# A change to a kernel

A Trainium2 kernel in raw Bass. Each change is traced through the code before it is run; then its result is given, and at the end why.

## The inputs

From the reference program:

~~~python
kernel_name = 'mk_prb_d1_jaxref_r4_78d7f6'
_drawn_inputs = setup_inputs
def setup_inputs(seed: int=0):
    np.random.seed(seed)
    _w = jnp.asarray
    def _L0_attn_setup():
        import jax, jax.numpy as jnp
        import numpy as np
        D_MODEL = 256
        D_STATE = 16
        D_CONV = 4
        EXPAND = 2
        D_INNER = D_MODEL * EXPAND
        B_SZ = 2
        SEQ = 1024
        key = jax.random.key(seed)
        ks = jax.random.split(key, 11)
        rn = lambda i, shape, scale=1.0: jax.random.normal(ks[i], shape, jnp.float32) * scale
        return {'x': rn(0, (B_SZ, SEQ, D_MODEL)), 'W_in': rn(1, (D_MODEL, D_INNER), D_MODEL ** (-0.5)), 'b_in': rn(2, (D_INNER,), 0.01), 'conv_w': rn(3, (D_INNER, 1, D_CONV), 0.1), 'conv_b': rn(4, (D_INNER,), 0.01), 'A': rn(5, (D_STATE, D_STATE), 0.1), 'Bp': rn(6, (D_STATE,)), 'Cp': rn(7, (D_STATE,)), 'Dp': rn(8, (1,)), 'W_out': rn(9, (D_INNER, D_MODEL), D_INNER ** (-0.5)), 'b_out': rn(10, (D_MODEL,), 0.01)}
    _L0_attn_in = _L0_attn_setup()
    def _L0_ffn_setup():
        import jax, jax.numpy as jnp
        import numpy as np
        NUM_HEADS = 16
        TOP_K = 2
        key = jax.random.key(seed)
        ks = jax.random.split(key, 5)
        B, S, D, E = (4, 512, 256, 8)
        scale = 0.02
        return {'x': jax.random.normal(ks[0], (B, S, D), dtype=jnp.float32), 'W_qkv': jax.random.normal(ks[1], (D, 3 * D), dtype=jnp.float32) * scale, 'b_qkv': jnp.zeros((3 * D,), dtype=jnp.float32), 'W_gate': jax.random.normal(ks[2], (D, E), dtype=jnp.float32) * scale, 'b_gate': jnp.zeros((E,), dtype=jnp.float32), 'W_experts': jax.random.normal(ks[3], (E, D, D), dtype=jnp.float32) * scale, 'b_experts': jnp.zeros((E, D), dtype=jnp.float32)}
    _L0_ffn_in = _L0_ffn_setup()
    _d = {'L0_attn_x': _L0_attn_in['x'], 'L0_attn_W_in': _L0_attn_in['W_in'], 'L0_attn_b_in': _L0_attn_in['b_in'], 'L0_attn_conv_w': _L0_attn_in['conv_w'], 'L0_attn_conv_b': _L0_attn_in['conv_b'], 'L0_attn_A': _L0_attn_in['A'], 'L0_attn_Bp': _L0_attn_in['Bp'], 'L0_attn_Cp': _L0_attn_in['Cp'], 'L0_attn_Dp': _L0_attn_in['Dp'], 'L0_attn_W_out': _L0_attn_in['W_out'], 'L0_attn_b_out': _L0_attn_in['b_out'], 'L0_ffn_W_qkv': _L0_ffn_in['W_qkv'], 'L0_ffn_b_qkv': _L0_ffn_in['b_qkv'], 'L0_ffn_W_gate': _L0_ffn_in['W_gate'], 'L0_ffn_b_gate': _L0_ffn_in['b_gate'], 'L0_ffn_W_experts': _L0_ffn_in['W_experts'], 'L0_ffn_b_experts': _L0_ffn_in['b_experts']}
    _x0 = _d['L0_attn_x']
    _d['L0_attn_x'] = jax.random.normal(jax.random.fold_in(jax.random.key(seed), 1), (8, 512, 256), dtype=_x0.dtype)
    del _x0
    return _d
def setup_inputs(seed=0):
    import zlib
    import numpy as np
    out = dict(_drawn_inputs(seed))
    spreads = {'L0_ffn_b_qkv': (0.0, 0.1),
     'L0_ffn_b_gate': (0.0, 0.273),
     'L0_ffn_b_experts': (0.0, 0.361)}
    factors = {'L0_attn_b_in': 8.0, 'L0_attn_b_out': 6.082, 'L0_ffn_W_qkv': 4.433}
    for name, (base, spread) in spreads.items():
        noise = np.random.default_rng([zlib.crc32(name.encode()), seed]).standard_normal(out[name].shape)
        drawn = base * np.exp(spread * noise) if base else spread * noise
        out[name] = jnp.asarray(drawn.astype(out[name].dtype))
    for name, factor in factors.items():
        out[name] = (out[name] * factor).astype(out[name].dtype)
    return out
~~~

## The kernel

This version passes the check below. Parts that the changes do not touch are left out, as marked.

~~~python
from contextlib import ExitStack
import concourse.bass as bass
from concourse import mybir
F32 = mybir.dt.float32
F32R = mybir.dt.float32r
ALU = mybir.AluOpType
ACT = mybir.ActivationFunctionType
AX = mybir.AxisListType
NB = 8
S = 512
D = 256
NG = 4 * NB
# ... lines 13 to 20 stand in the diff
    def name(self, key, sem, value):
        assert key not in self.at, key
        self.at[key] = (sem, value)
class Queue:
    def __init__(self, marks, sem):
        self.marks, self.sem, self.count, self.ops = marks, sem, 0, []
    def do(self, fn, needs=(), tell=None):
        if tell is not None:
            self.count += 1
            self.marks.name(tell, self.sem, self.count)
        self.ops.append((fn, list(needs), self.sem if tell is not None else None, 1))
    def dma(self, fn, needs, tell, sem, counts):
        counts[sem.name] = counts.get(sem.name, 0) + 16
        self.marks.name(tell, sem, counts[sem.name])
        self.ops.append((fn, list(needs), sem, 16))
    def emit(self, eng):
        seen = {}
        for fn, needs, sem, inc in self.ops:
            most = {}
            for key in needs:
                s, v = self.marks.at[key]
# ... lines 42 to 47 left out
            ins = fn(eng)
            if sem is not None:
                ins.then_inc(sem, inc)
def program(nc, x, wqk, bqk, wvg, bv, bg, win, bin_, cw, cb, A, AT, Bp, Cp, Dp, wout, bout, wexp, bexp, out, kd, rd):
    ctx = ExitStack()
    with ctx:
        def sb(name, shape, dt=F32):
            return ctx.enter_context(nc.sbuf_tensor(name, shape, dt))
# ... lines 56 to 62 stand in the diff
        qkh = sb("qkh", [128, 2, 512], F32R)
        qkl = sb("qkl", [128, 2, 512], F32R)
        wqkh = sb("wqkh", [128, 2, 512], F32R)
        wqkl = sb("wqkl", [128, 2, 512], F32R)
        wvh = sb("wvh", [128, 2, 264], F32R)
        wvl = sb("wvl", [128, 2, 264], F32R)
        winh = sb("winh", [128, 2, 512], F32R)
        winl = sb("winl", [128, 2, 512], F32R)
# ... lines 71 to 76 left out
        Bt = sb("Bt", [128, 4, 512])
        V = sb("V", [128, 2, 4, 16, 17])
        acc = sb("acc", [128, 3, 4, 256])
        xTh = sb("xTh", [128, 2, 512], F32R)
        xTl = sb("xTl", [128, 2, 512], F32R)
        xn = sb("xn", [128, 4, 256])
        xh = sb("xh", [128, 1024], F32R)
        xl = sb("xl", [128, 1024], F32R)
        yh = sb("yh", [128, 2, 512], F32R)
        yl = sb("yl", [128, 2, 512], F32R)
        ys = sb("ys", [128, 2, 512])
# ... lines 88 to 94 stand in the diff
        cpad = sb("cpad", [128, 4, 8])
        cT = sb("cT", [8, 512])
        wr = sb("wr", [128, 8])
        mx = sb("mx", [128, 2, 16])
        mh = sb("mh", [16, 128], F32R)
        ml = sb("ml", [16, 128], F32R)
        st6 = sb("st6", [128, 4, 6])
        mv = sb("mv", [128, 4, 2])
        rs = sb("rs", [128, 4])
        ve = sb("ve", [128, 4])
# ... lines 105 to 119 stand in the diff
        dpc = sb("dpc", [1, 1])
        xhn = xh[:, :].rearrange("p (a c) -> p a c", a=4)
        xln = xl[:, :].rearrange("p (a c) -> p a c", a=4)
        zh = xh[:, :].rearrange("p (a c) -> p a c", a=2)
        zl = xl[:, :].rearrange("p (a c) -> p a c", a=2)
        Rraw = ys[:, :, :].rearrange("p a c -> p (a c)")[:, 0:640]
        onesf = ot[:, 0:128]
        marks = Marks()
        counts = {}
        PE, DV, AC, PO, SP = (Queue(marks, sem(f"s_{n}")) for n in ("pe", "dve", "act", "pool", "sp"))
# ... lines 130 to 136 left out
        def F(ap):
            return ap.bitcast(F32)
        def dma(q, dst, src, needs, tell, s):
            q.dma(lambda e: e.dma_start(dst, src), needs, tell, s, counts)
        def load_x(b, q=SP):
            dma(q, acc[:, b % 3, :, :], x[b].rearrange("(a p) d -> p a d", p=128),
                [("store", b - 3)] if b >= 3 else [[], [("wl", "we2")], [("wl", "out")]][b], ("x", b), s_x[b % 3])
        def kp_rows(w):
            return w.rearrange("(k p) n -> p k n", p=128)
        stages = [
            ("qk", Pt[:, 0:2, :], wqk, wqkh, wqkl, 1.0),
            ("vg", Pt[:, 2:4, :].rearrange("p a c -> p (a c)")[:, 0:528].rearrange("p (k n) -> p k n", k=2),
# ... lines 149 to 155 stand in the diff
            ("we3", xn[:, :, :].rearrange("p a c -> p (a c)").rearrange("p (k n) -> p k n", k=2),
             wexp[:, 1536:2048], weh[:, :, 1536:2048], wel[:, :, 1536:2048], 1.0),
        ]
        load_x(0)
# ... lines 160 to 166 stand in the diff
        for n, (dst, src) in enumerate(small[:5]):
            dma(PO, dst, src, [], ("c", names[n]), s_c[n])
        for n, (key, stg, src, hi, lo, sc) in enumerate(stages[:7]):
            dma(SP if n % 2 == 0 else AC, stg, kp_rows(src), [], ("w", key), s_w[n])
            if n == 1:
                for i in (5, 6, 7):
                    dma(SP, small[i][0], small[i][1], [], ("c", names[i]), s_c[i])
        for i in range(8, 12):
            dma(SP, small[i][0], small[i][1], [], ("c", names[i]), s_c[i])
        dma(SP, be[:, :], bexp, [], ("c", "be"), s_c[12])
        PO.do(lambda e: e.memset(mhalf[:, :], -0.5), [], ("mhalf",))
        PO.do(lambda e: e.memset(ident[:, :], 0.0), [], ("id0",))
        PO.do(lambda e: e.affine_select(out=ident[:, :], in_=ident[:, :], compare_op=ALU.not_equal, fill=1.0,
                                        base=0, pattern=[[-1, 128]], channel_multiplier=1),
              [("id0",)], ("ident",))
        for k in range(8):
            PO.do(lambda e, k=k: e.memset(wr[:, k:k + 1], float(8 - k)), [], ("wr",) if k == 7 else None)
        PO.do(lambda e: e.memset(kp, 0.0), [], ("kp0",))
        PO.do(lambda e: e.memset(onesf, 1.0), [], ("ones",))
        PO.do(lambda e: e.memset(F(qst[64:96, :, :, :]), 0.0), [("ones",)], ("qpad",))
# ... lines 187 to 194 stand in the diff
                  [("w", key)], ("wh", key))
            h = hi[:, :, :] if key[0:2] != "we" else hi
            lw = lo[:, :, :] if key[0:2] != "we" else lo
            if sc != 1.0:
                for a in range(4):
                    eng.do(lambda e, a=a: e.scalar_tensor_tensor(out=lw[:, a, :], in0=stg[:, a, :], scalar=sc,
                                                                 in1=F(h)[:, a, :], op0=ALU.mult,
                                                                 op1=ALU.subtract),
# ... lines 203 to 208 stand in the diff
            DV.do(lambda e: e.bn_aggr(mv[:, a, :], st6[:, a, :]),
                  [("bn", b, a)] + ([("xn", b - 1, a)] if b else []), ("ag", b, a))
            if a == 3:
                DV.do(lambda e: e.tensor_scalar(ve[:, :], mv[:, :, 1], 1e-5, None, ALU.add),
                      [("ag", b, i) for i in range(4)], ("ve", b))
                PO.do(lambda e: e.tensor_tensor(rs[:, :], ve[:, :], mhalf[:, :], ALU.pow),
                      [("ve", b), ("mhalf",)], ("rs", b))
        def ln_norm(b, a):
            xa = acc[:, b % 3, a, :]
            DV.do(lambda e: e.tensor_scalar(xn[:, a, :], xa, mv[:, a, 0:1], rs[:, a:a + 1],
                                            ALU.subtract, ALU.mult),
                  [("rs", b)] + ([("xl", b - 1, a), ("T", b - 1, 1)] if b else []), ("xn", b, a))
            free = [("Y", b - 1, 3)] if b else []
# ... lines 222 to 232 stand in the diff
        def three(P, pairs, tell, needs, start=True, stop=True):
            n = 3 * len(pairs)
            k = 0
            for (lh, ll), (rh, rl) in pairs:
                for u, v in ((lh, rh), (ll, rh), (lh, rl)):
                    PE.do(lambda e, u=u, v=v, k=k: e.matmul(P, u, v, start=(start and k == 0),
                                                            stop=(stop and k == n - 1)),
                          needs if k == 0 else [], tell if k == n - 1 else None)
                    k += 1
        def unit_T(b, f):
            i, P, needs = bank()
            for a in range(4):
                PE.do(lambda e, a=a: e.transpose(P[:, 128 * a:128 * a + 128], xn[:, a, 128 * f:128 * f + 128],
# ... lines 246 to 254 stand in the diff
        def unit_V(b, a):
            i, P, needs = bank()
# ... lines 257 to 311 stand in the diff
            i, P, needs = bank()
            m = 2 * w + half
            cs = slice(128 * m, 128 * m + 128)
            three(P[:, :], [((wqkh[:, f, cs], wqkl[:, f, cs]), (xTh[:, f, :], xTl[:, f, :])) for f in range(2)],
# ... lines 316 to 326 stand in the diff
            fs = slice(128 * f, 128 * f + 128)
            k = 0
            for c, (lo, n, r) in enumerate(((0, 512, 128), (128, 384, 128), (256, 256, 128), (256, 256, 0))):
                for u, v in ((xhn, Rh), (xln, Rh), (xhn, Rl)):
                    PE.do(lambda e, c=c, lo=lo, n=n, r=r, u=u, v=v, k=k: e.matmul(
                        P[:, lo:lo + n], u[:, c, fs], v[:, r:r + n], start=(k == 0), stop=(k == 11)),
                        needs + [("xh", b, 3), ("xl", b, 3), ("Rh",), ("Rl",)] if k == 0 else [],
# ... lines 334 to 347 stand in the diff
            three(P[:, :], [((winh[:, f, ds], winl[:, f, ds]), (zh[:, f, :], zl[:, f, :])) for f in range(2)],
                  ("Y", b, d), needs + [("zh", b, 0), ("zh", b, 1), ("zl", b, 0), ("zl", b, 1),
# ... lines 350 to 369 stand in the diff
            if half == 1:
# ... lines 371 to 378 stand in the diff
            DV.do(lambda e: e.tensor_scalar(bw[:, d, :], cwc[:, d, :], binc[:, d:d + 1], None, ALU.mult),
                  [("c", "cw"), ("c", "bin")], ("bw", d))
            DV.do(lambda e: e.tensor_scalar(Bt[:, d, :], sr, cbc[:, d:d + 1], None, ALU.mult),
                  [("sr",), ("c", "cb"), ("wl", "we0"), ("wl", "we1")], ("B", d, -1))
            for s in range(4):
                DV.do(lambda e, s=s: e.scalar_tensor_tensor(out=Bt[:, d, s:512], in0=sr[:, 0:512 - s],
                                                            scalar=bw[:, d, 3 - s:4 - s], in1=Bt[:, d, s:512],
                                                            op0=ALU.mult, op1=ALU.add),
                      [("bw", d), ("B", d, s - 1)], ("B", d, s) if s < 3 else ("B", d))
        def unit_O(b, half, a2):
            i, P, needs = bank()
            ready = [("yh", 4 * b + 2 * half + k) for k in range(2)] + [("yl", 4 * b + 2 * half + k) for k in range(2)]
            ready += [("wh", "out"), ("wl", "out")]
            for a in (2 * a2, 2 * a2 + 1):
                o = P[:, 256 * (a % 2):256 * (a % 2) + 256]
                ts = slice(128 * a, 128 * a + 128)
                if half == 0:
                    PE.do(lambda e, a=a, o=o: e.matmul(o, cT[:, 128 * a:128 * a + 128], be[:, :],
                                                       start=True, stop=False),
                          needs + [("cT", b), ("c", "be")])
                three(o, [((yh[:, k, ts], yl[:, k, ts]), (wouth[:, 2 * half + k, :], woutl[:, 2 * half + k, :]))
# ... lines 400 to 408 stand in the diff
            return [last.get((b, a), ("ax", b, a))]
        def unit_M(b, n):
            i, P, needs = bank()
            a, e2 = n // 4, n % 4
            ts = slice(128 * a, 128 * a + 128)
            es = slice(512 * e2, 512 * e2 + 512)
# ... lines 415 to 428 stand in the diff
        def krylov(s):
            i, P, needs = bank()
            m = 1 << s
            pw = Pm[:, s % 2, 0:16]
            pt = Pm[:, s % 2, 16:32]
            need = needs + [("pm", s), ("kv", s - 1) if s else ("c", "Bp")]
            PE.do(lambda e: e.matmul(P[0:16, 0:m], pt, V0[:, 0:m], start=True, stop=True), need,
                  ("kx", s) if s == 8 else None)
            if s < 8:
                PE.do(lambda e: e.matmul(P[0:16, 256:272], pt, pw, start=True, stop=True))
                PE.do(lambda e: e.matmul(P[0:16, 272:288], pw, pt, start=True, stop=True), [], ("kx", s))
                DV.do(lambda e: e.tensor_copy(Pm[:, (s + 1) % 2, :], P[0:16, 256:288]), [("kx", s)],
                      ("pm", s + 1))
            DV.do(lambda e: e.tensor_copy(V0[:, m:2 * m], P[0:16, 0:m]), [("kx", s)], ("kv", s))
            fill["read"][i] = [("kv", s)] + ([("pm", s + 1)] if s < 8 else [])
        def response():
# ... lines 445 to 447 left out
            DV.do(lambda e: e.tensor_copy(kp[:, 256:768], P[0:1, :]), [("kr",), ("kp0",)], ("kp1",))
            DV.do(lambda e: e.tensor_tensor(kp[:, 256:257], kp[:, 256:257], dpc[:, :], ALU.add),
                  [("kp1",), ("c", "Dp")], ("kp",))
            fill["read"][i] = [("kp1",)]
            dma(SP, kd[:, 0:768], kp, [("kp",)], ("kd",), s_k)
            dma(SP, bass.AP(rd.tensor, 0, [[897, 128], [1, 767]]), bass.AP(kd.tensor, 1, [[0, 128], [1, 767]]),
                [("kd",)], ("rd",), s_k)
            dma(SP, Rraw, rd[:, 127:767], [("rd",)], ("Rraw",), s_k)
            AC.do(lambda e: e.copy(Rh[:, :], Rraw), [("Rraw",)], ("Rh",))
            DV.do(lambda e: e.tensor_tensor(Rl[:, :], Rraw, F(Rh[:, :]), ALU.subtract), [("Rh",)], ("Rl",))
        SR = th[:, :]
        def steps():
# ... lines 460 to 464 left out
            DV.do(lambda e: e.tensor_copy(SR, P[:, :]), [("ss",), ("Rl",)], ("sr",))
            fill["read"][i] = [("sr",)]
            marks.at[("s_ready",)] = marks.at[("sr",)]
        def stack(g):
            r, p = g % 3, 64 * (g % 2)
            b, half = g // 4, (g % 4) // 2
            need = [("qkh", b, half, 0), ("qkh", b, half, 1), ("qkl", b, half, 0), ("qkl", b, half, 1)]
            if g >= 3:
                need += [("ST", 16 * (g - 3) + 15)]
            parts = [(qst, 0, qkh, 0), (qst, 1, qkh, 0), (qst, 2, qkl, 0), (qst, 3, qkl, 0),
                     (kst, 0, qkh, 1), (kst, 1, qkl, 1), (kst, 2, qkh, 1), (kst, 3, qkl, 1)]
            for k, (dst, row, src, w) in enumerate(parts):
                dma(SP, F(dst[16 * row:16 * row + 16, r, :, :]), F(src[p:p + 64, w, :]), need, ("st", g, k), s_st[r])
        def scores(n):
            g, j, a = n // 16, n % 16 // 4, n % 4
            r = g % 3
            P = SB[n % 2]
            need = [("mx", n - 2)] if n >= 2 else []
            if n % 16 == 0:
                need += [("st", g, k) for k in range(8)] + [("qpad",), ("kpad",)]
            PE.do(lambda e: e.matmul(P[:, :], qst[0:96, r, j, 128 * a:128 * a + 128], kst[0:96, r, j, :],
                                     start=True, stop=True), need, ("S", n))
            DV.do(lambda e: e.tensor_reduce(mx[:, g % 2, n % 16:n % 16 + 1], P[:, :], AX.X, ALU.max),
                  [("S", n)] + ([("mt", g - 2)] if g >= 2 and n % 16 == 0 else []), ("mx", n))
        def maxima(g):
            i, P, needs = bank()
# ... lines 491 to 497 stand in the diff
            for k, m in enumerate((mh, ml)):
                dma(SP, F(qst[96 + k:97 + k, g % 3, :, :]), F(m[:, :]), [("ml", g)]
                    + ([("ST", 16 * (g - 3) + 15)] if g >= 3 else []), ("mr", g, k), s_m[g % 3])
        def turned(n):
            g, a, j = n // 16, n % 16 // 4, n % 4
            r = g % 3
            P = TB[n % 2]
            need = [("ex", n - 2)] if n >= 2 else []
            if n % 16 == 0:
                need += [("mr", g, 0), ("mr", g, 1), ("kneg",)]
# ... lines 508 to 526 stand in the diff
            i, P, needs = bank()
            for a in range(4):
                PE.do(lambda e, a=a: e.transpose(P[:, 128 * a:128 * a + 128], ot[:, 128 * a:128 * a + 128],
# ... lines 530 to 551 stand in the diff
        common = [(10, unit_QK, 1, 0), (14, unit_QK, 1, 1), (18, unit_M, 7), (19, unit_M, 8), (21, unit_M, 9),
                  (22, unit_M, 10), (24, unit_M, 11), (25, unit_M, 12), (27, unit_M, 13), (28, unit_M, 14),
                  (30, unit_M, 15)]
        usual = [(-32, unit_T, 0), (-31, unit_T, 1), (-29, unit_Z, 0), (-28, unit_Z, 1), (-25, unit_V, 0),
                 (-24, unit_V, 1), (-23, unit_V, 2), (-22, unit_V, 3), (-21, unit_QK, 0, 0), (-19, unit_QK, 0, 1),
                 (-17, unit_Y, 0), (-15, unit_C), (-14, unit_Y, 1), (-12, unit_M, 0), (-10, unit_M, 1),
# ... lines 558 to 576 stand in the diff
            put(-39, 1, ln_norm, 0, a)
        put(-39, 2, split, 0, DV)
        put(-39, 2, split, 1, DV)
        def we3():
            key, stg, src, hi, lo, sc = stages[7]
            dma(SP, stg, kp_rows(src), [("T", 0, 1), ("xl", 0, 3)], ("w", key), s_w[7])
        put(-30, 9, we3)
# ... lines 584 to 594 stand in the diff
            put(16 * g + 15 + PV_LAG + 1, 3, outputs_a, g)
            put(16 * g + 15 + PV_LAG + 2, 4, outputs_b, g)
        for n in range(NI):
# ... lines 598 to 605 stand in the diff
        @block.tensor
        def _(e):
            PE.emit(e)
        @block.vector
        def _(e):
            DV.emit(e)
        @block.scalar
        def _(e):
            AC.emit(e)
        @block.gpsimd
        def _(e):
            PO.emit(e)
        @block.sync
        def _(e):
            SP.emit(e)
def kernel(**inputs):
# ... lines 622 to 630 left out
    lay = {
        "x": t["L0_attn_x"],
        "wqk": heads(wqkv[:, 0:512]),
        "bqk": heads(bqkv[0:512]).reshape(4, 128).T,
        "wvg": _np.concatenate([wqkv[:, 512:768], t["L0_ffn_W_gate"]], axis=1),
        "bv": _np.broadcast_to(bqkv[512:768], (128, 256)),
        "bg": _np.broadcast_to(t["L0_ffn_b_gate"], (128, 8)),
        "win": t["L0_attn_W_in"],
        "bin": t["L0_attn_b_in"].reshape(4, 128).T,
        "cw": t["L0_attn_conv_w"].reshape(4, 128, 4).transpose(1, 0, 2),
        "cb": t["L0_attn_conv_b"].reshape(4, 128).T,
        "A": t["L0_attn_A"],
        "AT": t["L0_attn_A"].T,
# ... lines 644 to 647 left out
        "bout": _np.broadcast_to(t["L0_attn_b_out"], (128, 256)),
# ... lines 649 to 652 left out
    arrays, args = {}, []
    for name, a in lay.items():
        a = _np.ascontiguousarray(a)
        arrays[f"in_{name}"] = a
        args.append(nc.dram_tensor(f"in_{name}", a.shape, _mybir.dt.from_np(a.dtype), kind="ExternalInput").ap())
# ... lines 658 to 660 left out
    program(nc, *args, o, kd, rd)
    r = _run(nc, [arrays], core_ids=[0])
    return r.results[0]["out_0"]
~~~

## The check

Each version is built for the chip and then run in the instruction-level simulator with its race detector on. The run must end, and the outputs must be finite and agree with the reference within bounds. A version can fail by a data race, a semaphore race, a deadlock, NaN or inf, wrong values, a read of memory that it has not written, or a refusal by the build. The simulator fills memory that was never written with NaN and refuses most reads of bytes that still belong to an earlier tile.

## Change 1, to the kernel above

~~~diff
--- before.py
+++ after.py
@@ -13,8 +13,8 @@
 NI = 16 * NG
 ST_LAG = 21
 PV_LAG = ST_LAG + 3
-NP = 6
-NE = 8
+NP = 5
+GSTEP = 3
 class Marks:
     def __init__(self):
         self.at = {}
@@ -56,7 +56,7 @@
         def sem(name):
             return ctx.enter_context(nc.semaphore(name))
         PS = [ctx.enter_context(nc.psum_tensor(f"PS{i}", [128, 512], F32)) for i in range(8)]
-        SB, TB, OB, FB = PS[0:2], PS[2:4], PS[4:6], PS[6:8]
+        SB, TB, OB, FB = PS[0:2], PS[2:4], PS[4], PS[5:8]
         qst = sb("qst", [98, 3, 4, 512], F32R)
         kst = sb("kst", [98, 3, 4, 512], F32R)
         Pt = sb("Pt", [128, NP, 512])
@@ -88,7 +88,6 @@
         th = sb("th", [128, 512])
         ot = sb("ot", [128, 512])
         ident = sb("ident", [128, 128])
-        bvb = sb("bvb", [128, 256])
         boutb = sb("boutb", [128, 256])
         bgb = sb("bgb", [128, 8])
         be = sb("be", [8, 256])
@@ -105,15 +104,17 @@
         mhalf = sb("mhalf", [128, 4])
         rc = sb("rc", [128, 16])
         at = sb("at", [128, 256])
+        mt = sb("mt", [128, 2, 2, 256])
+        bvb = at[:, :]
         bq = sb("bq", [128, 4])
         binc = sb("binc", [128, 4])
         cwc = sb("cwc", [128, 4, 4])
         cbc = sb("cbc", [128, 4])
         bw = sb("bw", [128, 4, 4])
-        G = sb("G", [128, 10, 4, 8])
+        G = sb("G", [128, 6, 4, 8])
         g4 = sb("g4", [128, 6, 4])
-        am = sb("am", [16, 2, 16])
-        Pm = sb("Pm", [16, 2, 32])
+        am = ot[0:16, 128:160].rearrange("p (a c) -> p a c", a=2)
+        Pm = ot[0:16, 192:256].rearrange("p (a c) -> p a c", a=2)
         cpc = sb("cpc", [16, 1])
         V0 = th[0:16, :]
         kp = ys[0:1, :, :].rearrange("p a c -> p (a c)")[:, 0:768]
@@ -149,7 +150,7 @@
              wvg, wvh, wvl, 1.0),
             ("we0", Bt[:, 0:2, :], wexp[:, 0:512], weh[:, :, 0:512], wel[:, :, 0:512], 1.0),
             ("we1", Bt[:, 2:4, :], wexp[:, 512:1024], weh[:, :, 512:1024], wel[:, :, 512:1024], 1.0),
-            ("in", Pt[:, 4:6, :], win, winh, winl, 1.0),
+            ("in", mt[:, :, :, :].rearrange("p a b c -> p a (b c)"), win, winh, winl, 1.0),
             ("out", acc[:, 2, :, :], wout, wouth, woutl, 0.5),
             ("we2", acc[:, 1, :, :].rearrange("p a c -> p (a c)").rearrange("p (k n) -> p k n", k=2),
              wexp[:, 1024:1536], weh[:, :, 1024:1536], wel[:, :, 1024:1536], 1.0),
@@ -160,7 +161,7 @@
         small = [
             (am[:, 0, :], A), (am[:, 1, :], AT), (V0[:, 0:1], Bp.rearrange("(p o) -> p o", o=1)),
             (cpc[:, :], Cp.rearrange("(p o) -> p o", o=1)), (dpc[:, :], Dp.rearrange("(p o) -> p o", o=1)),
-            (bq[:, :], bqk), (bvb[:, :], bv), (bgb[:, :], bg),
+            (bq[:, :], bqk), (bvb, bv), (bgb[:, :], bg),
             (binc[:, :], bin_), (cwc[:, :, :], cw), (cbc[:, :], cb), (boutb[:, :], bout),
         ]
         names = ["A", "AT", "Bp", "Cp", "Dp", "bq", "bv", "bg", "bin", "cw", "cb", "bout"]
@@ -187,8 +188,7 @@
         PO.do(lambda e: e.memset(F(kst[64:96, :, :, :]), 0.0), [("qpad",)], ("kpad",))
         PO.do(lambda e: e.memset(F(kst[96:98, :, :, :]), -1.0), [("kpad",)], ("kneg",))
         PO.do(lambda e: e.memset(V[:, :, :, :, 16:17], 1.0), [("kneg",)], ("vone",))
-        for i in range(2):
-            DV.do(lambda e, i=i: e.memset(OB[i][:, :], 0.0), [], ("oz", i))
+        DV.do(lambda e: e.memset(OB[:, :], 0.0), [], ("oz",))
         def split(n, eng):
             key, stg, src, hi, lo, sc = stages[n]
             AC.do(lambda e: e.activation(hi[:, :, :] if key[0:2] != "we" else hi, stg, ACT.Copy, scale=sc),
@@ -203,6 +203,8 @@
                            [("wh", key)], ("wl", key) if a == 3 else None)
             else:
                 eng.do(lambda e: e.tensor_tensor(lw, stg, F(h), ALU.subtract), [("wh", key)], ("wl", key))
+        PO.do(lambda e: e.tensor_tensor(boutb[:, :], boutb[:, :], bvb, ALU.add), [("c", "bout"), ("c", "bv")],
+              ("bsum",))
         def ln_stats(b, a):
             xa = acc[:, b % 3, a, :]
             DV.do(lambda e: e.bn_stats(st6[:, a, :], xa), [("x", b)], ("bn", b, a))
@@ -222,11 +224,17 @@
             PO.do(lambda e: e.tensor_copy(xhn[:, a, :], xn[:, a, :]), [("xn", b, a)] + free, ("xh", b, a))
             PO.do(lambda e: e.tensor_tensor(xln[:, a, :], xn[:, a, :], F(xhn[:, a, :]), ALU.subtract),
                   [("xh", b, a)], ("xl", b, a))
-            PO.do(lambda e: e.tensor_tensor(xa, xa, boutb[:, :], ALU.add), [("xn", b, a), ("c", "bout")],
+            PO.do(lambda e: e.tensor_tensor(xa, xa, boutb[:, :], ALU.add), [("xn", b, a), ("bsum",)],
                   ("ax", b, a))
-        fill = {"n": 0, "read": [[], []]}
+        plan = {}
+        now = [0]
+        def put(s, order, fn, *args):
+            plan.setdefault(s, []).append((order, len(plan[s]) if s in plan else 0, fn, args))
+        def later(k, order, fn, *args):
+            put(now[0] + k, order, fn, *args)
+        fill = {"n": 0, "read": [[], [], []]}
         def bank():
-            i = fill["n"] % 2
+            i = fill["n"] % 3
             fill["n"] += 1
             needs, fill["read"][i] = fill["read"][i], []
             return i, FB[i], needs
@@ -246,9 +254,11 @@
                                                  ident[:, :]),
                       needs + [("xn", b, a), ("ident",)], ("T", b, f) if a == 3 else None)
             free = [("M", b - 1, 15), ("QK", b - 1, 1, 1)] if b else []
-            AC.do(lambda e: e.copy(xTh[:, f, :], P[:, :]), [("T", b, f)] + free, ("xTh", b, f))
-            DV.do(lambda e: e.tensor_tensor(xTl[:, f, :], P[:, :], F(xTh[:, f, :]), ALU.subtract),
-                  [("xTh", b, f)], ("xTl", b, f))
+            def read():
+                AC.do(lambda e: e.copy(xTh[:, f, :], P[:, :]), [("T", b, f)] + free, ("xTh", b, f))
+                DV.do(lambda e: e.tensor_tensor(xTl[:, f, :], P[:, :], F(xTh[:, f, :]), ALU.subtract),
+                      [("xTh", b, f)], ("xTl", b, f))
+            later(1, 1, read)
             fill["read"][i] = [("xTl", b, f)]
         def xT_ready(b):
             return [("xTh", b, 0), ("xTh", b, 1), ("xTl", b, 0), ("xTl", b, 1)]
@@ -257,55 +267,59 @@
             ts = slice(128 * a, 128 * a + 128)
             three(P[:, 0:264], [((xTh[:, f, ts], xTl[:, f, ts]), (wvh[:, f, :], wvl[:, f, :])) for f in range(2)],
                   ("V", b, a), needs + xT_ready(b) + [("wh", "vg"), ("wl", "vg")])
-            DV.do(lambda e: e.tensor_tensor(V[:, b % 2, a, :, 0:16],
-                                            P[:, 0:256].rearrange("p (h d) -> p h d", h=16),
-                                            bvb[:, :].rearrange("p (h d) -> p h d", h=16), ALU.add),
-                  [("V", b, a), ("c", "bv")] + ([("PV", 64 * (b - 2) + 63)] if b >= 2 else []), ("Vs", b, a))
-            DV.do(lambda e: e.tensor_tensor(G[:, 0, a, :], P[:, 256:264], bgb[:, :], ALU.add),
-                  [("V", b, a), ("c", "bg")] + ([("g", b - 1, "c")] if b else []), ("lg", b, a))
-            fill["read"][i] = [("Vs", b, a), ("lg", b, a)]
-            if a == 3:
-                gate(b)
+            def read():
+                AC.do(lambda e: e.copy(V[:, b % 2, a, :, 0:16], P[:, 0:256].rearrange("p (h d) -> p h d", h=16)),
+                      [("V", b, a)] + ([("PV", 64 * (b - 2) + 63)] if b >= 2 else []), ("Vs", b, a))
+                DV.do(lambda e: e.tensor_tensor(G[:, 0, a, :], P[:, 256:264], bgb[:, :], ALU.add),
+                      [("Vs", b, a), ("c", "bg")] + ([("g", b - 1, "c")] if b else []), ("lg", b, a))
+                if a == 3:
+                    gate(b)
+            later(1, 1, read)
+            fill["read"][i] = [("lg", b, a)]
         def gate(b):
             def bc(v):
                 return v.unsqueeze(2).to_broadcast([128, 4, 8])
+            count = [0]
+            def stage(q, *args):
+                count[0] += 1
+                later(1 + count[0] // GSTEP, 3, q.do, *args)
             def step(key, fn, needs):
-                DV.do(fn, [("g", b, k) for k in needs], ("g", b, key))
-            DV.do(lambda e: e.tensor_reduce(g4[:, 0, :], G[:, 0, :, :], AX.X, ALU.max),
+                stage(DV, fn, [("g", b, k) for k in needs], ("g", b, key))
+            stage(DV, lambda e: e.tensor_reduce(g4[:, 0, :], G[:, 0, :, :], AX.X, ALU.max),
                   [("lg", b, a) for a in range(4)], ("g", b, "m"))
-            step("s", lambda e: e.tensor_tensor(G[:, 1, :, :], G[:, 0, :, :], bc(g4[:, 0, :]), ALU.subtract), ["m"])
-            AC.do(lambda e: e.activation(G[:, 2, :, :], G[:, 1, :, :], ACT.Exp), [("g", b, "s")], ("g", b, "e"))
-            step("z", lambda e: e.tensor_reduce(g4[:, 1, :], G[:, 2, :, :], AX.X, ALU.add), ["e"])
+            step("s", lambda e: e.tensor_tensor(G[:, 0, :, :], G[:, 0, :, :], bc(g4[:, 0, :]), ALU.subtract), ["m"])
+            stage(AC, lambda e: e.activation(G[:, 1, :, :], G[:, 0, :, :], ACT.Exp), [("g", b, "s")], ("g", b, "e"))
+            step("z", lambda e: e.tensor_reduce(g4[:, 1, :], G[:, 1, :, :], AX.X, ALU.add), ["e"])
             step("r", lambda e: e.reciprocal(g4[:, 2, :], g4[:, 1, :]), ["z"])
-            step("g", lambda e: e.tensor_tensor(G[:, 3, :, :], G[:, 2, :, :], bc(g4[:, 2, :]), ALU.mult), ["r"])
-            src, val = 3, "g"
+            step("g", lambda e: e.tensor_tensor(G[:, 2, :, :], G[:, 1, :, :], bc(g4[:, 2, :]), ALU.mult), ["r"])
+            src, val = 2, "g"
             wrb = wr[:, :].unsqueeze(1).to_broadcast([128, 4, 8])
             for r in range(2):
                 step(f"x{r}", lambda e, src=src: e.tensor_reduce(g4[:, 3, :], G[:, src, :, :], AX.X, ALU.max),
                      [val] if r == 0 else [val, "q0"])
-                step(f"q{r}", lambda e, src=src: e.tensor_tensor(G[:, 4, :, :], G[:, src, :, :],
+                step(f"q{r}", lambda e, src=src: e.tensor_tensor(G[:, 3, :, :], G[:, src, :, :],
                                                                  bc(g4[:, 3, :]), ALU.is_ge),
                      [f"x{r}"] + (["k0"] if r else []))
-                DV.do(lambda e: e.tensor_tensor(G[:, 5, :, :], G[:, 4, :, :], wrb, ALU.mult),
+                stage(DV, lambda e: e.tensor_tensor(G[:, 3, :, :], G[:, 3, :, :], wrb, ALU.mult),
                       [("g", b, f"q{r}"), ("wr",)], ("g", b, f"w{r}"))
-                step(f"y{r}", lambda e: e.tensor_reduce(g4[:, 4, :], G[:, 5, :, :], AX.X, ALU.max), [f"w{r}"])
-                step(f"k{r}", lambda e, r=r: e.tensor_tensor(G[:, 6 + r, :, :], G[:, 5, :, :], bc(g4[:, 4, :]),
+                step(f"y{r}", lambda e: e.tensor_reduce(g4[:, 4, :], G[:, 3, :, :], AX.X, ALU.max), [f"w{r}"])
+                step(f"k{r}", lambda e, r=r: e.tensor_tensor(G[:, 4 + r, :, :], G[:, 3, :, :], bc(g4[:, 4, :]),
                                                              ALU.is_equal), [f"y{r}"])
                 if r == 0:
-                    step("d", lambda e: e.scalar_tensor_tensor(out=G[:, 8, :, :], in0=G[:, 6, :, :], scalar=-2.0,
-                                                               in1=G[:, 3, :, :], op0=ALU.mult, op1=ALU.add),
+                    step("d", lambda e: e.scalar_tensor_tensor(out=G[:, 0, :, :], in0=G[:, 4, :, :], scalar=-2.0,
+                                                               in1=G[:, 2, :, :], op0=ALU.mult, op1=ALU.add),
                          ["k0"])
-                    src, val = 8, "d"
-            step("t", lambda e: e.tensor_tensor(G[:, 9, :, :], G[:, 6, :, :], G[:, 7, :, :], ALU.add), ["k1"])
-            free = [("M", b - 1, 15), ("g", b - 1, "u"), ("Ms", b - 1, 15)] if b else []
-            DV.do(lambda e: e.tensor_tensor(cpad[:, :, :], G[:, 3, :, :], G[:, 9, :, :], ALU.mult),
+                    src, val = 0, "d"
+            step("t", lambda e: e.tensor_tensor(G[:, 1, :, :], G[:, 4, :, :], G[:, 5, :, :], ALU.add), ["k1"])
+            free = [("M", b - 1, 15), ("g", b - 1, "u"), ("Mc", b - 1, 15, 1)] if b else []
+            stage(DV, lambda e: e.tensor_tensor(cpad[:, :, :], G[:, 2, :, :], G[:, 1, :, :], ALU.mult),
                   [("g", b, "t")] + free, ("g", b, "c"))
         def unit_C(b):
             i, P, needs = bank()
             for a in range(4):
                 PE.do(lambda e, a=a: e.transpose(P[0:8, 128 * a:128 * a + 128], cpad[:, a, :], ident[:, :]),
                       needs + [("g", b, "c"), ("ident",)] if a == 0 else [], ("g", b, "u") if a == 3 else None)
-            DV.do(lambda e: e.tensor_copy(cT[:, :], P[0:8, :]),
+            later(1, 1, AC.do, lambda e: e.copy(cT[:, :], P[0:8, :]),
                   [("g", b, "u")] + ([("O", b - 1, 0, 1)] if b else []), ("cT", b))
             fill["read"][i] = [("cT", b)]
         def unit_QK(b, half, w):
@@ -316,11 +330,13 @@
                   ("QK", b, half, w), needs + xT_ready(b) + [("wh", "qk"), ("wl", "qk")])
             g = 4 * b + 2 * half
             free = [("st", g - 1, k) for k in range(8)] if g else []
-            AC.do(lambda e: e.activation(qkh[:, w, :], P[:, :], ACT.Identity, bias=bq[:, m:m + 1]),
-                  [("QK", b, half, w), ("c", "bq")] + free, ("qkh", b, half, w))
-            DV.do(lambda e: e.scalar_tensor_tensor(out=qkl[:, w, :], in0=P[:, :], scalar=bq[:, m:m + 1],
-                                                   in1=F(qkh[:, w, :]), op0=ALU.add, op1=ALU.subtract),
-                  [("qkh", b, half, w), ("c", "bq")] + free, ("qkl", b, half, w))
+            def read():
+                AC.do(lambda e: e.activation(qkh[:, w, :], P[:, :], ACT.Identity, bias=bq[:, m:m + 1]),
+                      [("QK", b, half, w), ("c", "bq")] + free, ("qkh", b, half, w))
+                later(0, 6, DV.do, lambda e: e.scalar_tensor_tensor(
+                    out=qkl[:, w, :], in0=P[:, :], scalar=bq[:, m:m + 1], in1=F(qkh[:, w, :]), op0=ALU.add,
+                    op1=ALU.subtract), [("qkh", b, half, w), ("c", "bq")] + free, ("qkl", b, half, w))
+            later(1, 1, read)
             fill["read"][i] = [("qkl", b, half, w)]
         def unit_Z(b, f):
             i, P, needs = bank()
@@ -334,14 +350,15 @@
                         ("Z", b, f) if k == 11 else None)
                     k += 1
             fill["read"][i] = [("zl", b, f)]
+            fill["z", f] = P
+            def read(g):
+                Q = fill["z", g]
+                AC.do(lambda e: e.copy(zh[:, g, :], Q[:, :]), [("Z", b, 0), ("Z", b, 1)], ("zh", b, g))
+                DV.do(lambda e: e.tensor_tensor(zl[:, g, :], Q[:, :], F(zh[:, g, :]), ALU.subtract),
+                      [("zh", b, g)], ("zl", b, g))
             if f == 1:
                 for g in range(2):
-                    j = (i + 1 + g) % 2
-                    Q = FB[j]
-                    AC.do(lambda e, g=g, Q=Q: e.copy(zh[:, g, :], Q[:, :]), [("Z", b, 0), ("Z", b, 1)],
-                          ("zh", b, g))
-                    DV.do(lambda e, g=g, Q=Q: e.tensor_tensor(zl[:, g, :], Q[:, :], F(zh[:, g, :]), ALU.subtract),
-                          [("zh", b, g)], ("zl", b, g))
+                    later(1, 1 + 4 * g, read, g)
         def unit_Y(b, d):
             i, P, needs = bank()
             ds = slice(128 * d, 128 * d + 128)
@@ -350,20 +367,21 @@
                                         ("wh", "in"), ("wl", "in")])
             y = ys[:, d % 2, :]
             prev = ("y", b, d - 2) if d >= 2 else (("y", b - 1, d + 2) if b else ("s_ready",))
-            DV.do(lambda e: e.scalar_tensor_tensor(out=y, in0=P[:, :], scalar=cwc[:, d, 3:4], in1=Bt[:, d, :],
+            later(1, 1, DV.do,
+                  lambda e: e.scalar_tensor_tensor(out=y, in0=P[:, :], scalar=cwc[:, d, 3:4], in1=Bt[:, d, :],
                                                    op0=ALU.mult, op1=ALU.add),
                   [("Y", b, d), ("B", d), prev, ("c", "cw")], ("v", b, d, 0))
             for s in (1, 2, 3):
-                DV.do(lambda e, s=s: e.scalar_tensor_tensor(out=y[:, s:512], in0=P[:, 0:512 - s],
+                later(1 + s // 2, 5 if s % 2 else 1, DV.do, lambda e, s=s: e.scalar_tensor_tensor(out=y[:, s:512], in0=P[:, 0:512 - s],
                                                             scalar=cwc[:, d, 3 - s:4 - s], in1=y[:, s:512],
                                                             op0=ALU.mult, op1=ALU.add),
                       [("v", b, d, s - 1)], ("v", b, d, s))
             fill["read"][i] = [("v", b, d, 3)]
             n = 4 * b + d
             last = ("yl", n - 1) if n else None
-            AC.do(lambda e: e.activation(th[:, :], y, ACT.Tanh, scale=0.5),
+            later(3, 1, AC.do, lambda e: e.activation(th[:, :], y, ACT.Tanh, scale=0.5),
                   [("v", b, d, 3)] + ([last, ("yh", n - 1)] if last else [("B", k) for k in range(4)]), ("th", b, d))
-            DV.do(lambda e: e.scalar_tensor_tensor(out=th[:, :], in0=th[:, :], scalar=1.0, in1=y,
+            later(3, 5, DV.do, lambda e: e.scalar_tensor_tensor(out=th[:, :], in0=th[:, :], scalar=1.0, in1=y,
                                                    op0=ALU.add, op1=ALU.mult), [("th", b, d)], ("y", b, d))
             hb, half = d % 2, d // 2
             free = []
@@ -371,8 +389,8 @@
                 free = [("O", b, 0, 0), ("O", b, 0, 1)]
             elif b:
                 free = [("O", b - 1, 1, 0), ("O", b - 1, 1, 1)]
-            AC.do(lambda e: e.copy(yh[:, hb, :], th[:, :]), [("y", b, d)] + free, ("yh", n))
-            PO.do(lambda e: e.tensor_tensor(yl[:, hb, :], th[:, :], F(yh[:, hb, :]), ALU.subtract),
+            later(4, 1, AC.do, lambda e: e.copy(yh[:, hb, :], th[:, :]), [("y", b, d)] + free, ("yh", n))
+            later(4, 5, PO.do, lambda e: e.tensor_tensor(yl[:, hb, :], th[:, :], F(yh[:, hb, :]), ALU.subtract),
                   [("yh", n)] + free, ("yl", n))
         def bias_tile(d):
             sr = SR
@@ -400,9 +418,11 @@
                           for k in range(2)],
                       ("O", b, half, a2) if a % 2 else None, needs + ready, start=(half == 1))
             v = acc[:, b % 3, 2 * a2:2 * a2 + 2, :].rearrange("p a c -> p (a c)")
-            DV.do(lambda e: e.tensor_tensor(v, P[:, :], v, ALU.add),
-                  [("O", b, half, a2)] + grown(b, 2 * a2) + grown(b, 2 * a2 + 1), ("Os", b, half, a2))
-            last[(b, 2 * a2)] = last[(b, 2 * a2 + 1)] = ("Os", b, half, a2)
+            def read():
+                DV.do(lambda e: e.tensor_tensor(v, P[:, :], v, ALU.add),
+                      [("O", b, half, a2)] + grown(b, 2 * a2) + grown(b, 2 * a2 + 1), ("Os", b, half, a2))
+                last[(b, 2 * a2)] = last[(b, 2 * a2 + 1)] = ("Os", b, half, a2)
+            later(1, 1, read)
             fill["read"][i] = [("Os", b, half, a2)]
         last = {}
         def grown(b, a):
@@ -415,14 +435,20 @@
             three(P[:, :], [((xTh[:, f, ts], xTl[:, f, ts]), (weh[:, f, es], wel[:, f, es])) for f in range(2)],
                   ("M", b, n), needs + xT_ready(b) + [("wh", f"we{e2}"), ("wl", f"we{e2}")])
             v = acc[:, b % 3, a, :]
+            t = n % 2
+            def scale(k):
+                free = [("Ms", b, n - 2, k)] if n > 1 else ([("Ms", b - 1, n + 14, k)] if b else [("wh", "in"), ("wl", "in")])
+                AC.do(lambda e: e.activation(mt[:, t, k, :], P[:, 256 * k:256 * k + 256], ACT.Copy,
+                                             scale=cpad[:, a, 2 * e2 + k:2 * e2 + k + 1]),
+                      [("M", b, n), ("g", b, "c")] + free, ("Mc", b, n, k))
+            def add(k):
+                PO.do(lambda e: e.tensor_tensor(v, v, mt[:, t, k, :], ALU.add),
+                      [("Mc", b, n, k)] + grown(b, a), ("Ms", b, n, k))
+                last[(b, a)] = ("Ms", b, n, k)
             for k in range(2):
-                tell = ("Ms", b, n) if k else ("Ms0", b, n)
-                DV.do(lambda e, k=k: e.scalar_tensor_tensor(out=v, in0=P[:, 256 * k:256 * k + 256],
-                                                            scalar=cpad[:, a, 2 * e2 + k:2 * e2 + k + 1], in1=v,
-                                                            op0=ALU.mult, op1=ALU.add),
-                      [("M", b, n), ("g", b, "c")] + grown(b, a), tell)
-                last[(b, a)] = tell
-            fill["read"][i] = [("Ms", b, n)]
+                later(1, 1 + 4 * k, scale, k)
+                later(2, 1 + 4 * k, add, k)
+            fill["read"][i] = [("Mc", b, n, 1)]
         for k in range(2):
             AC.do(lambda e, k=k: e.activation(Pm[:, 0, 16 * k:16 * k + 16], am[:, k, :], ACT.Tanh),
                   [("c", "A"), ("c", "AT")], ("pm", 0) if k else None)
@@ -491,7 +517,7 @@
             PE.do(lambda e: e.transpose(P[0:16, 0:128], mx[:, g % 2, :], ident[:, :]),
                   needs + [("mx", 16 * g + 15), ("ident",)], ("mt", g))
             free = [("mr", g - 1, 0), ("mr", g - 1, 1)] if g else []
-            DV.do(lambda e: e.tensor_copy(mh[:, :], P[0:16, 0:128]), [("mt", g)] + free, ("mh", g))
+            AC.do(lambda e: e.copy(mh[:, :], P[0:16, 0:128]), [("mt", g)] + free, ("mh", g))
             DV.do(lambda e: e.tensor_tensor(ml[:, :], P[0:16, 0:128], F(mh[:, :]), ALU.subtract), [("mh", g)],
                   ("ml", g))
             fill["read"][i] = [("ml", g)]
@@ -508,19 +534,19 @@
             PE.do(lambda e: e.matmul(P[:, :], kst[0:98, r, j, 128 * a:128 * a + 128], qst[0:98, r, j, :],
                                      start=True, stop=True), need, ("ST", n))
             AC.do(lambda e: e.activation(Pt[:, n % NP, :], P[:, :], ACT.Exp, scale=0.25),
-                  [("ST", n)] + ([("PV", n - NP)] if n >= NP else [("wl", "qk"), ("wl", "vg"), ("wl", "in")]),
+                  [("ST", n)] + ([("PV", n - NP)] if n >= NP else [("wl", "qk"), ("wl", "vg")]),
                   ("ex", n))
         def values(n):
             g, a, j = n // 16, n % 16 // 4, n % 4
             b, h = g // 4, 4 * (g % 4) + j
-            O = OB[g % 2]
+            O = OB
             need = [("ex", n)]
             if n % 16 == 0:
-                need += [("Vs", b, 3), ("vone",), ("oz", g % 2)] + ([("oc", g - 2)] if g >= 2 else [])
+                need += [("Vs", b, 3), ("vone",), ("oz",)] + ([("oc", g - 1)] if g else [])
             PE.do(lambda e: e.matmul(O[32 * j:32 * j + 17, :], V[:, b % 2, a, h, :], Pt[:, n % NP, :],
                                      start=(a == 0), stop=(a == 3)), need, ("PV", n))
         def outputs_a(g):
-            AC.do(lambda e: e.copy(ot[:, :], OB[g % 2][:, :]),
+            AC.do(lambda e: e.copy(ot[:, :], OB[:, :]),
                   [("PV", 16 * g + 15)] + ([("ox", g - 1)] if g else [("ss",)]), ("oc", g))
         def outputs_b(g):
             b = g // 4
@@ -530,22 +556,20 @@
                                                  ident[:, :]),
                       needs + [("oc", g)] if a == 0 else [], ("ox", g) if a == 3 else None)
             O4 = P[:, :].rearrange("p (a c) -> p a c", c=32)
-            DV.do(lambda e: e.reciprocal(rc[:, :].unsqueeze(2), O4[:, :, 16:17]),
+            later(1, 1, DV.do, lambda e: e.reciprocal(rc[:, :].unsqueeze(2), O4[:, :, 16:17]),
                   [("ox", g)] + ([("an", g - 1)] if g else []), ("rc", g))
-            DV.do(lambda e: e.tensor_tensor(at[:, :].rearrange("p (a c) -> p a c", c=16), O4[:, :, 0:16],
+            later(1, 5, DV.do, lambda e: e.tensor_tensor(at[:, :].rearrange("p (a c) -> p a c", c=16), O4[:, :, 0:16],
                                             rc[:, :].unsqueeze(2).to_broadcast([128, 16, 16]), ALU.mult),
-                  [("rc", g)] + ([("ad", g - 1)] if g else []), ("an", g))
+                  [("rc", g)] + ([("ad", g - 1)] if g else [("bsum",)]), ("an", g))
             fill["read"][i] = [("an", g)]
             c = 64 * (g % 4)
             v = acc[:, b % 3, :, c:c + 64]
-            PO.do(lambda e: e.tensor_tensor(v, v, at[:, :].rearrange("p (a c) -> p a c", a=4), ALU.add),
-                  [("an", g)] + [k for a in range(4) for k in grown(b, a)], ("ad", g))
+            later(2, 3, lambda: PO.do(
+                lambda e: e.tensor_tensor(v, v, at[:, :].rearrange("p (a c) -> p a c", a=4), ALU.add),
+                [("an", g)] + [k for a in range(4) for k in grown(b, a)], ("ad", g)))
             if g % 4 == 3:
-                dma(SP, out[b].rearrange("(a p) d -> p a d", p=128), acc[:, b % 3, :, :],
+                later(3, 3, dma, SP, out[b].rearrange("(a p) d -> p a d", p=128), acc[:, b % 3, :, :],
                     [("ad", g - k) for k in range(4)], ("store", b), s_o)
-        plan = {}
-        def put(s, order, fn, *args):
-            plan.setdefault(s, []).append((order, len(plan[s]) if s in plan else 0, fn, args))
         def units(b, table):
             for s, fn, *args in table:
                 put(64 * b + s, 5, fn, b, *args)
@@ -558,19 +582,20 @@
                  (-8, unit_M, 2), (-6, unit_O, 0, 0), (-4, unit_O, 0, 1), (-3, unit_M, 3), (-1, unit_Y, 2),
                  (1, unit_M, 4), (3, unit_Y, 3), (5, unit_M, 5), (7, unit_M, 6), (12, unit_O, 1, 0),
                  (16, unit_O, 1, 1)] + common
-        first = [(-32, unit_T, 0), (-31, unit_T, 1), (-25, unit_V, 0), (-26, unit_QK, 0, 0), (-27, unit_QK, 0, 1),
-                 (-24, unit_V, 1), (-23, unit_V, 2), (-22, unit_V, 3), (2, unit_C), (1, unit_M, 0), (3, unit_M, 1),
-                 (4, unit_M, 2), (5, unit_Z, 0), (6, unit_Z, 1), (7, unit_M, 3), (8, unit_Y, 0), (9, unit_M, 4),
-                 (11, unit_Y, 1), (13, unit_M, 5), (15, unit_M, 6), (16, unit_O, 0, 0), (17, unit_O, 0, 1),
-                 (17, unit_Y, 2), (20, unit_Y, 3), (23, unit_O, 1, 0), (25, unit_O, 1, 1)] + common
+        first = [(-32, unit_T, 0), (-31, unit_T, 1), (-30, unit_QK, 0, 0), (-29, unit_QK, 0, 1), (-28, unit_V, 0),
+                 (-27, unit_V, 1), (-26, unit_V, 2), (-25, unit_V, 3), (-15, unit_C), (2, unit_M, 0), (3, unit_M, 1),
+                 (4, unit_M, 2), (6, unit_M, 3), (8, unit_M, 4), (11, unit_M, 5), (13, unit_M, 6), (17, unit_Z, 0),
+                 (18, unit_Z, 1), (20, unit_Y, 0), (22, unit_Y, 1), (25, unit_Y, 2), (26, unit_O, 0, 0),
+                 (27, unit_O, 0, 1), (29, unit_Y, 3), (34, unit_O, 1, 0), (35, unit_O, 1, 1)] + common
         units(0, first)
-        for b in range(1, NB):
+        units(1, [(s + (4 if s < -20 else 0), *rest) for s, *rest in usual])
+        for b in range(2, NB):
             units(b, usual)
         for b in range(1, NB):
             put(64 * b - 70 if b > 1 else -10, 0, load_x, b)
             for a in range(4):
-                put(64 * b - 46 + a, 6, ln_stats, b, a)
-                put(64 * b - 42 + 2 * a, 6, ln_norm, b, a)
+                put(64 * b - 46 + a + (6 if b == 1 else 0), 6, ln_stats, b, a)
+                put(64 * b - 42 + 2 * a + (5 if b == 1 else 0), 6, ln_norm, b, a)
         for a in range(4):
             put(-40, 1, ln_stats, 0, a)
         for a in range(4):
@@ -584,11 +609,11 @@
         for k, n in enumerate((2, 3, 4, 5, 6, 7)):
             put(-20 + k, 3, split, n, DV if n in (5,) else PO)
         for s in range(9):
-            put(-33 + s if s < 2 else -33 + s, 7, krylov, s)
-        put(-22, 7, response)
-        put(-1, 7, steps)
+            put(1 + s, 7, krylov, s)
+        put(10, 7, response)
+        put(16, 1, steps)
         for d in range(4):
-            put(4 + d, 6, bias_tile, d)
+            put(17 + d, 6, bias_tile, d)
         for g in range(NG):
             put(max(16 * g - 11, -11) if g > 1 else (-11 if g == 0 else 0), 1, stack, g)
             put(16 * g + 17, 4, maxima, g)
@@ -598,8 +623,9 @@
             put(n, 2, scores, n)
             put(n + ST_LAG, 2, turned, n)
             put(n + PV_LAG, 2, values, n)
-        for s in sorted(plan):
-            for order, k, fn, args in sorted(plan[s], key=lambda t: t[:2]):
+        while plan:
+            now[0] = min(plan)
+            for order, k, fn, args in sorted(plan.pop(now[0]), key=lambda t: t[:2]):
                 fn(*args)
         SP.do(lambda e: e.nop(), [("store", NB - 1)])
         block = ctx.enter_context(nc.Block())
~~~

### Trace

1. Hunks in order:
- `NP` goes 6→5 and `GSTEP = 3` is new.
- PSUM is regrouped: `OB` is the single bank 4, `FB` is banks 5, 6 and 7.
- `bvb` moves onto `at`, `am` and `Pm` move onto `ot[0:16, 128:256]`, `mt` [128,2,2,256] is new, and `G` shrinks from 10 to 6 planes.
- Stage "in" moves from `Pt[:, 4:6]` to `mt`. There is one `oz` memset.
- `bsum` folds bv into `boutb` on Pool.
- `put` moves up, `later` is new, and `bank()` cycles over three banks.
- The reads in T, V, C, QK, Z, Y, O, M and `outputs_b` are recorded at later steps.
- `gate` is spread over steps and reuses planes.
- M becomes an ACT scale into `mt` plus a Pool add.
- `mh` moves to ACT. `exp` drops `("wl", "in")`. `values` waits `("oc", g - 1)`.
- The tables, krylov, response and steps are retimed, and the plan drains by smallest step.

2. Space. `mt` adds 4096 bytes per partition. Removed are 2048 (Pt), 1024 (bvb), 512 (G), 128 (am) and 256 (Pm). Net growth is 128 bytes. Some allocations are in left-out lines, so the total cannot be formed. PSUM remains eight tensors.

3. Is `bvb` on `at` safe? The DMA ("c","bv") writes it, and the only reader is the Pool add told as `bsum`. The first overwrite is "an" for g = 0, whose needs end in `else [("bsum",)]`. Adding bv once after normalising by the ones column equals adding it to V, since the weights sum to one and columns 64·(g%4) follow the head order. Closed.

4. Are `am`/`Pm` in `ot` safe? `onesf` is `ot[:, 0:128]`, disjoint from columns 128–255. `outputs_a(0)` overwrites `ot` after `("ss",)`. The krylov matmuls that read `Pm` precede that point on TensorE, and the skill's TensorE page has matmuls complete in program order. The lines that record `ss` are left out, so this rests on the name alone.

5. `mt` reuse. `scale(k)` for n = 0, 1 of batch 0 waits `("wh", "in"), ("wl", "in")`. n = 2 waits ("Ms",0,0,k), and n = 0 of batch 1 waits ("Ms",0,14,k). The slot is `n % 2`, so every overwrite waits for its reader. Operands: ACT reads PSUM with a [128,1] scale, and Pool touches only SBUF (`mt`, `acc`). Both placements are legal by the memory pages.

6. `G` reuse. Plane 0 holds the logits, then the shifted logits, then "d". Plane 3 holds q, then w in place. Each step waits for its predecessor, and plane 0's next batch waits ("g", b-1, "c"). The values hold.

7. Deferral creates a new question: can an in-order queue wait on a mark recorded later behind something that itself waits on that queue? Engine queues are FIFO, and TensorE reorders only weight loads, never a matmul past an earlier blocked matmul. `emit` places each op in recorded order with its waits.

8. `OB` first. `values(n)` is put at n + 24 with order 2, `turned(n)` at n + 21 with order 2, `scores(n)` at n with order 2. `outputs_a(g)` is put at `16 * g + 15 + PV_LAG + 1` with order 3, which is 16g + 40. For equal order the insertion index decides. The loop `for n in range(NI)` inserts by rising n, so at step 40 the order-2 list is values(16), turned(19), scores(40).

9. Step 40 by hand:
- values(16) has g = 1 and n % 16 = 0, so `([("oc", g - 1)] if g else [])` gives ("oc", 0). TensorE's next op blocks there.
- turned(19) then appends its ST matmul to TensorE, behind values(16), and its `exp` to ACT with need ("ST", 19).
- Order 3 then records `AC.do(lambda e: e.copy(ot[:, :], OB[:, :])` telling ("oc", 0). On ACT it stands behind exp(19).

10. Could anything release that chain? TensorE at values(16) needs oc 0. ACT must first finish exp(19). exp(19) needs ST 19, which stands behind values(16) on TensorE. `exp` adds only PV 14 to its needs, so no alternative producer exists. The old form waited `("oc", g - 2)`, which at g = 1 was no wait, and at g = 2 was a mark recorded sixteen steps earlier. With one bank the wait names a mark recorded later in the same step. This is a closed cycle that no timing can break.

11. Middle and last trips repeat it: at g = 16, values(256) at step 280 needs oc 15, recorded at step 280 order 3 behind exp(259). For g = 31, values(496) at step 520 needs oc 30, also recorded at step 520, behind exp(499). The first instance is therefore step 40.

12. `gate` as well. Stages count m, s, e, z, r, g (6), x0 q0 w0 y0 k0 d (12), five more (17), t and c (19). The last goes to `later(1 + 19 // 3, ...)`, seven steps after `gate` runs. Batch 0: V 3 at −25, read at −24, c at −17, unit_C at −15. That one is in order.

13. Batch 1: V 3 shifts by 4 to 64 − 18 = 46, read at 47, c at 54. unit_C has s = −15, not below −20, so it stays at 49. TensorE's first transpose waits ("g", 1, "c"). Before that mark VectorE carries the `tensor_reduce` of scores(50), whose matmul stands behind unit_C. This is a second certain cycle.

14. Batch 2 onward: V 3 at −22, read −21, c at −14 order 3, unit_C at −15 order 5. The reduce of the score at step −14 has order 2, ahead of c on VectorE. The same cycle recurs without the shift.

15. Is an earlier fault visible? Before step 40 in batch 0, response at step 10 precedes unit_Z at 17, and steps at 16 precedes bias_tile at 17 and unit_Y at 20. unit_C at −15 has its mark at −17. `OB` is zeroed once, and values(0) waits `("oz",)`. The three-bank rotation carries a reader mark for each bank. No unordered access shows in the printed lines.

16. Weighing: the single `OB` bank makes TensorE wait for an ACT copy queued behind an exponential that needs a later TensorE matmul. It holds on every schedule and comes first. The unit_C cycle would follow it. The forecast is that the run stops with the engines waiting on one another.

Verdict before the run: it deadlocks (chance of passing: 3 in 100).

### Result

The version deadlocked.

~~~text
DeadlockException: Deadlock detected!
simulate(): machine quiescent with 53 timeline(s) still parked — deadlock:
  core 0 I-10614: parked on SemWait { wait: SyncWait { sync_type: semaphore, id: 101, ant_name: Some("s_dve"), wait_mode: sem_ge_imm, wait_value: Some(162), wait_reg: None }, receive_overhead_ns: 0 }
  core 0 I-423: parked on SemWait { wait: SyncWait { sync_type: semaphore, id: 101, ant_name: Some("s_dve"), wait_mode: sem_ge_imm, wait_value: Some(147), wait_reg: None }, receive_overhead_ns: 29 }
  core 
~~~

## Trying a fix

The message is cut: two of 53 parked waits show, both on `s_dve`, for 147 and 162. Batch 1 puts `ln_norm(1, 0)` at 64-42+5 = 27 and `ln_stats(1, 3)` at 64-46+3+6 = 27, both order 6; the norm is inserted first. VectorE therefore waits for ("rs", 1), whose Pool op needs ("ve", 1), recorded behind that wait. Printed lines number ("xn", 1, 0) 143 and ("ve", 1) 146, so the counter stops at 142; one mark in left-out lines would likely make the Pool wait 147. The `5 if b == 1` offset sets it off. The norm must follow all statistics, hence 6. Cycles of steps 9 and 14 also hold: record `outputs_a` before `values`, and `unit_C` after batch 1's mark at 54.

~~~diff
--- before.py
+++ after.py
@@ -579,5 +579,5 @@
         usual = [(-32, unit_T, 0), (-31, unit_T, 1), (-29, unit_Z, 0), (-28, unit_Z, 1), (-25, unit_V, 0),
                  (-24, unit_V, 1), (-23, unit_V, 2), (-22, unit_V, 3), (-21, unit_QK, 0, 0), (-19, unit_QK, 0, 1),
-                 (-17, unit_Y, 0), (-15, unit_C), (-14, unit_Y, 1), (-12, unit_M, 0), (-10, unit_M, 1),
+                 (-17, unit_Y, 0), (-9, unit_C), (-14, unit_Y, 1), (-12, unit_M, 0), (-10, unit_M, 1),
                  (-8, unit_M, 2), (-6, unit_O, 0, 0), (-4, unit_O, 0, 1), (-3, unit_M, 3), (-1, unit_Y, 2),
                  (1, unit_M, 4), (3, unit_Y, 3), (5, unit_M, 5), (7, unit_M, 6), (12, unit_O, 1, 0),
@@ -596,5 +596,5 @@
             for a in range(4):
                 put(64 * b - 46 + a + (6 if b == 1 else 0), 6, ln_stats, b, a)
-                put(64 * b - 42 + 2 * a + (5 if b == 1 else 0), 6, ln_norm, b, a)
+                put(64 * b - 42 + 2 * a + (6 if b == 1 else 0), 6, ln_norm, b, a)
         for a in range(4):
             put(-40, 1, ln_stats, 0, a)
@@ -618,5 +618,5 @@
             put(max(16 * g - 11, -11) if g > 1 else (-11 if g == 0 else 0), 1, stack, g)
             put(16 * g + 17, 4, maxima, g)
-            put(16 * g + 15 + PV_LAG + 1, 3, outputs_a, g)
+            put(16 * g + 15 + PV_LAG + 1, 1, outputs_a, g)
             put(16 * g + 15 + PV_LAG + 2, 4, outputs_b, g)
         for n in range(NI):
~~~

Batch 1 norms fall at 28 to 34, after ("ve", 1) and before `unit_T` at 36. At order 1 the `ot` copy precedes both `values` and the exponential. `unit_C` at -9 follows the last gate mark in every batch, and ("cT", b) is recorded before `unit_O` at -6. A recount of the three-bank rotation finds no new cycle. What remains is batch 1's `scale` at 53, ahead of its gate mark at 54, and races or a space overflow in left-out lines. Chance of passing: 77 in 100.

The patched version passed the check.

The run confirms that the three edits together remove the deadlock; no run tested one of them alone, and the patched version was not run on a chip. The try guessed at left-out lines for 147. Against "likely make the Pool wait 147": printed tells already put ("Os", 0, 0, 1) there, which `unit_Y(0, 3)` needs for its bank. If the left-out lines tell nothing on VectorE, that mark belongs to step 28, so VectorE stopped before the cycle of step 40. The try's "in every batch" is loose: `unit_C` moves to -9 only from batch 1 on, and batch 0 keeps -15, after its mark at -17. The patch cures the cycles and gives up slack between `unit_C` and `unit_O`. Batch 1's `scale` at 53 could still move behind 54.

## Why change 1 failed

In an in-order queue, a wait must not name a mark whose producer stands behind it, directly or through another engine. Here VectorE reaches itself through the Pool `pow`. Before the change every batch recorded its last `ln_stats` one step before `ln_norm`: batch 1 at 21 and 22. The new offsets, 6 and 5, took that step away and left the tie to insertion order.

The same rule governs the two later cycles, which were cured in the same run and not run alone:
- With two output banks, `values` waited for ("oc", g - 2), recorded sixteen steps earlier. One bank needs ("oc", g - 1), so its copy must be recorded before an exponential whose matmul stands behind that wait on TensorE.
- `gate` used to record all its operations when the last `unit_V` ran, ahead of `unit_C`. Once they are spread, VectorE reduces scores that stand behind `unit_C` on TensorE before it reaches ("g", b, "c"). Recording `unit_C` after that mark breaks the cycle.

The skill's PSUM page calls VectorE, ScalarE and GpSimd queues strict FIFO, and TensorE's matmuls start in program order, so a chip would hang too.

The trace in hindsight. The first cause was missed: the outcome was reached through later cycles, both real. Steps 9 and 13 decided the forecast, and their step numbers recount correctly: 40 for ("oc", 0), 49 against 54 for `unit_C`.

Step 16 is false in "comes first": `ln_norm(1, 0)` blocks VectorE at step 27. Step 15 looked before step 40 only "in batch 0", so batch 1's `ln_stats` and `ln_norm` went untested.

Step 4 rested on left-out lines for `ss`, and step 2 could form no total. The patched version has none of the three cycles. It keeps the shared `at`, `ot` and `mt` buffers, which settles those doubts for the simulator.

To carry over. When a schedule of in-order queues is retimed, list for each wait the step, order and insertion index at which its mark is recorded, including ties within one step and waits that pass through another engine back to the same queue.
